# A change to a kernel

A Trainium2 kernel in raw Bass. Each change is traced through the code before it is run; then its result is given, and at the end why.

## The inputs

From the reference program:

~~~python
kernel_name = 'mk_macaron_d4_jaxref_r8_a52e1c'
~~~

The reference program's inputs, by name, type and shape:

~~~text
L0_attn_x: float32 [8, 256, 128]
L0_attn_w_qkv: float32 [128, 384]
L0_attn_w_out: float32 [128, 128]
L0_ffn_wqkv: float32 [2, 128, 1536]
L0_ffn_q_scale: float32 [2, 64]
L0_ffn_k_scale: float32 [2, 64]
L0_ffn_wo: float32 [2, 512, 128]
L0_ffn_ln_g: float32 [2, 128]
L0_ffn_ln_b: float32 [2, 128]
L0_ffn_w1: float32 [2, 128, 682]
L0_ffn_b1: float32 [2, 682]
L0_ffn_w2: float32 [2, 341, 128]
L0_ffn_b2: float32 [2, 128]
L1_attn_w_qkv: float32 [128, 384]
L1_attn_b_qkv: float32 [384]
L1_attn_w_out: float32 [128, 128]
L1_attn_b_out: float32 [128]
L1_ffn_W_fc: float32 [512, 128]
L1_ffn_W_proj: float32 [128, 512]
L2_attn_random_phases: float32 [128]
L2_attn_W_mag: float32 [128, 128]
L2_attn_b_mag: float32 [128]
L2_attn_W_q: float32 [128, 128]
L2_attn_b_q: float32 [128]
L2_attn_ln_g: float32 [512]
L2_attn_ln_b: float32 [512]
L2_attn_W1: float32 [256, 512]
L2_attn_b1: float32 [256]
L2_attn_W2: float32 [128, 256]
L2_attn_b2: float32 [128]
L2_ffn_W: float32 [128, 128]
L2_ffn_b: float32 [128]
L2_ffn_V_r: float32 [128, 32]
L2_ffn_C: float32 [128, 32]
L3_attn_gamma: float32 [128]
L3_attn_w_qkva: float32 [384, 128]
L3_ffn_ln1_g: float32 [128]
L3_ffn_ln1_b: float32 [128]
L3_ffn_ln2_g: float32 [128]
L3_ffn_ln2_b: float32 [128]
L3_ffn_mha_wq: float32 [2, 128, 16, 8]
L3_ffn_mha_bq: float32 [2, 16, 8]
L3_ffn_mha_wk: float32 [2, 128, 16, 8]
L3_ffn_mha_bk: float32 [2, 16, 8]
L3_ffn_mha_wv: float32 [2, 128, 16, 8]
L3_ffn_mha_bv: float32 [2, 16, 8]
L3_ffn_mha_wo: float32 [2, 16, 8, 128]
L3_ffn_mha_bo: float32 [2, 128]
L3_ffn_mha_rw: float32 [128, 2]
L3_ffn_mha_rb: float32 [2]
L3_ffn_ffn_rw: float32 [128, 8]
L3_ffn_ffn_rb: float32 [8]
L3_ffn_fw1: float32 [8, 128, 256]
L3_ffn_fw2: float32 [8, 256, 128]
~~~

## The kernel

This version passes the check below. Parts that the changes do not touch are left out, as marked.

~~~python
from contextlib import ExitStack
import numpy as np
import concourse.bass as bass
from concourse import mybir
F32 = mybir.dt.float32
BF16 = mybir.dt.bfloat16
U32 = mybir.dt.uint32
ALU = mybir.AluOpType
ACT = mybir.ActivationFunctionType
AXX = mybir.AxisListType.X
P = 128
BATCH, SEQ = 8, 256
TOKENS = BATCH * SEQ
CHUNK = 512
NCHUNK = TOKENS // CHUNK
PER = CHUNK // SEQ
# ... lines 17 to 24 left out
HEADS, KD = 16, P // 16
# ... lines 26 to 48 left out
PARTS, STACKS = 3, 4
# ... lines 50 to 65 left out
        self.sem, self.base = sem, base
# ... lines 67 to 70 left out
        self.eng, self.sem, self.n = eng, sem, 0
    def did(self, inst):
        inst.then_inc(self.sem, 1)
        self.n += 1
    def wait_ge(self):
        self.eng.wait_ge(self.sem, self.n)
# ... lines 77 to 79 left out
    def take(self, columns, rows=P):
        at = self.used
        self.used += columns
        assert self.used <= self.columns, (self.used, self.columns)
        return self.whole[0:rows, at:at + columns]
    def take_bf16(self, columns, rows=P):
# ... lines 86 to 92 left out
class Kern:
    def __init__(self, nc, ctx, ins, out):
# ... lines 95 to 107 left out
        self.ps = ctx.enter_context(nc.psum_tensor("ps", [P, BANKS, BANK], F32))
        self.scratch = nc.dram_tensor("scratch", (STACKS, 2 * (PARTS + 2), P, SEQ), BF16, kind="Internal").ap()
# ... lines 110 to 151 left out
    def wait_ge(self, eng, flag, n):
        if n > 0:
            eng.wait_ge(flag.sem, flag.at(n))
# ... lines 155 to 166 left out
class Norm(Stage):
    def __init__(self, k, src, dst, eps, sq, sd, scale=None, shift=None, centers=(0, 2, 4, 6), means=(1, 3, 5, 7), tag="norm"):
# ... lines 169 to 171 left out
        self.src, self.dst, self.eps, self.sq, self.sd, self.scale, self.shift = src, dst, eps, sq, sd, scale, shift
        self.centered, self.squared, self.summed = self.sig("centered", NCHUNK), self.sig("squared", NCHUNK), self.sig("summed", NCHUNK)
# ... lines 174 to 177 left out
    def wait_done(self, eng, c):
        self.wait_ge(eng, self.done, c + 1)
    def center(self, c):
        self.k.mm(self.k.ps[:, self.centers[c], :], self.k.K("center"), self.src[:, chunk(c)]).then_inc(self.centered.sem, 1)
    def mean(self, eng, c):
        self.wait_ge(eng, self.squared, c + 1)
        self.k.mm(self.k.ps[:, self.means[c], :], self.k.K("mean"), self.sq[:, chunk(c)]).then_inc(self.summed.sem, 1)
    def square(self, eng, c):
        self.wait_ge(eng, self.centered, c + 1)
        self.k.nc.scalar.activation(self.sq[:, chunk(c)], self.k.ps[:, self.centers[c], :], ACT.Square).then_inc(self.squared.sem, 1)
    def invert(self, eng, c):
        k, S, sd = self.k, self.k.nc.scalar, self.sd[:, chunk(c)]
        self.wait_ge(eng, self.summed, c + 1)
        S.activation(sd, k.ps[:, self.means[c], :], ACT.Ln, bias=k.C(self.eps)).then_inc(self.logged.sem, 1)
        self.wait_ge(eng, self.logged, c + 1)
        S.activation(sd, sd, ACT.Exp, scale=-0.5).then_inc(self.inverted.sem, 1)
    def finish(self, eng, ch, c):
        k, x, V, d = self.k, self.k.ps[:, self.centers[c], :], self.k.nc.vector, self.dst[:, chunk(c)]
# ... lines 196 to 203 left out
    def tensor(self, eng, src_ready=None):
# ... lines 205 to 218 left out
    def vector(self, eng, ch, each=None):
# ... lines 220 to 231 left out
class L0Norm(Stage):
# ... lines 233 to 238 left out
    def scalar(self, eng, ch):
# ... lines 240 to 243 left out
        n.invert(eng, 0)
        n.square(eng, 2)
        n.invert(eng, 1)
        n.square(eng, 3)
        n.invert(eng, 2)
# ... lines 249 to 254 stand in the diff
            self.attend.make_table(x)
        n.finish(eng, ch, 0)
        n.wait_done(eng, 0)
# ... lines 258 to 263 stand in the diff
    def __init__(self, k, l):
        super().__init__(k, "l0_attend")
        a = self.arena
        self.l, self.w = l, f"L0f{l}"
        self.H = [a.take(CHUNK) for _ in range(2)]
        self.tabs = [a.take(2 * SEQ).rearrange("p (t s) -> p t s", t=2) for _ in range(4)]
# ... lines 270 to 282 stand in the diff
        self.low_shifted, self.high_shifted = self.sig("low_shifted", C), self.sig("high_shifted", C)
        self.projected, self.squared, self.rotated, self.placed = (self.sig(n, N) for n in ("projected", "squared", "rotated", "placed"))
        self.norm_summed, self.norm_copied, self.columned = (self.sig(n, C) for n in ("norm_summed", "norm_copied", "columned"))
        self.rooted, self.rn_ready, self.mixed = (self.sig(n, k_) for n, k_ in (("rooted", C), ("rn_ready", C), ("mixed", 32 * BATCH)))
        self.clamped, self.logged = self.sig("clamped", C), self.sig("logged", C)
        self.widened, self.spread, self.normed = self.sig("widened", BATCH), self.sig("spread", BATCH), self.sig("normed", G)
        self.valued, self.v_copied = self.sig("valued", self.TILES * C), self.sig("v_copied", self.TILES * C)
        self.half_scored = self.sig("half_scored", G - self.PAIRED)
        self.scored, self.topped, self.weighed, self.o_copied = (self.sig(n, G) for n in ("scored", "topped", "weighed", "o_copied"))
        self.exped, self.inverted, self.scaled, self.turned, self.turn_copied = (
            self.sig(n, 2 * G) for n in ("exped", "inverted", "scaled", "turned", "turn_copied"))
        self.summed, self.added = self.sig("summed", BATCH), self.sig("added", BATCH)
    def steps(self):
        return range(-6, self.GROUPS + 3)
    def pair_at(self, G):
        return G + 6 if G + 6 < 4 * NCHUNK else None
    def value_at(self, G):
        return G + 3 if 1 <= G + 3 < 2 * BATCH else None
    def normed_at(self, G):
        return (G + 2) // 4 if G % 4 == 2 and 0 <= G + 2 < self.GROUPS else None
# ... lines 303 to 317 stand in the diff
    def batch_at(self, G):
        return (G - 4) // 2 if G >= 4 and G % 2 == 0 else None
    def live(self, G):
        return 0 <= G < self.GROUPS
# ... lines 322 to 348 stand in the diff
        o.then_inc(self.norm_summed.sem, 1)
    def score(self, eng, G):
# ... lines 351 to 358 stand in the diff
        for js in ((0, 1), (2, 3)) if self.late(G) else ((0, 1, 2, 3),):
            if js == (2, 3):
                o.then_inc(self.half_scored.sem, 1)
                self.wait_ge(eng, self.half_scored, G - self.PAIRED + 1)
            for x in range(2):
                for w in range(2):
# ... lines 365 to 371 stand in the diff
                    for w in range(2):
                        q0 = at + t * P + w * WINDOW
                        for j in js:
                            rows = slice(32 * j, 32 * j + 32)
                            kb = y[rows, 4 + 2 * g + half, at:at + SEQ]
                            o = mm(self.scores(G, j)[w * WINDOW:(w + 1) * WINDOW, t * P:(t + 1) * P], y[rows, 2 * g + half, q0:q0 + WINDOW],
                                   self.keys(kb, w) if t else kb[:, 0:P], start=False, stop=half == 1)
        o.then_inc(self.scored.sem, 1)
# ... lines 380 to 385 left out
    def all_scores(self, G):
        ps = self.k.ps
        if self.late(G):
            return ps[:, 2 * (G % 2):2 * (G % 2) + 2, :].rearrange("p x (y t s) -> p y x t s", y=2, t=2)
        return ps[:, 0:4, 0:SEQ].rearrange("p (y x) (t s) -> p y x t s", y=2, t=2)
# ... lines 391 to 394 left out
        G = q // 2 + 1
# ... lines 396 to 404 left out
    def turn(self, eng, q):
        k, G, p = self.k, q // 2, q % 2
# ... lines 407 to 414 left out
        else:
            self.wait_ge(eng, self.o_copied, G)
            self.wait_ge(eng, self.added, min((G - 1) // 2, self.OUT_AWAY))
# ... lines 418 to 420 left out
        o.then_inc(self.turned.sem, 1)
# ... lines 422 to 435 left out
    def sum_heads(self, eng, b):
        k = self.k
        self.wait_ge(eng, self.o_copied, 2 * b + 2 if b >= self.OUT_AWAY else 2 * b + 3)
        if b == self.OUT_AWAY:
            self.wait_ge(eng, self.normed, self.GROUPS)
        elif b > self.OUT_AWAY:
            self.wait_ge(eng, self.added, b)
        for j in range(4):
            o = k.mm(k.ps[:, self.out_bank(b), 0:SEQ], k.wp(self.w, "wo")[:, j * P:(j + 1) * P], self.oT[b % 2][:, j, :], start=j == 0, stop=j == 3)
        o.then_inc(self.summed.sem, 1)
    def tensor(self, eng, ch):
        k, ps = self.k, self.k.ps
        if self.r < DEPTH:
# ... lines 449 to 458 stand in the diff
            if self.batch_at(G) is not None:
                self.sum_heads(eng, self.batch_at(G))
            if G == self.GROUPS:
# ... lines 462 to 469 left out
            if c is not None:
                self.wait_ge(eng, self.norm_copied, c + 1)
# ... lines 472 to 481 stand in the diff
                self.project(eng, G, 1)
            if G == self.GROUPS:
                self.glu.norm.mean(eng, 1)
                self.wait_ge(eng, self.turn_copied, 2 * self.GROUPS - 1)
# ... lines 486 to 490 left out
            if G == self.GROUPS + 1:
                self.wait_ge(eng, self.turn_copied, 2 * self.GROUPS)
                self.glu.norm.mean(eng, 2)
    def center(self, eng, c):
        self.wait_ge(eng, self.exped, 2 * self.GROUPS if c else 2 * self.GROUPS - 2)
# ... lines 496 to 499 left out
    def shift_next(self, eng, c):
        self.wait_ge(eng, self.valued, self.TILES * NCHUNK)
        self.wait_ge(eng, self.rotated, self.BLOCKS * NCHUNK)
        self.wait_ge(eng, self.added, PER * (c + 1))
    def spread_norms(self, eng, c, b):
        k = self.k
        self.wait_ge(eng, self.widened, PER * c + b + 1)
        self.wait_ge(eng, self.clamped, c + 1)
        self.wait_ge(eng, self.normed, 2 * (PER * c + b))
        for g in range(2):
            for t in range(2):
                at, wide = g * SEQ + t * P, (2 * t + g) * P
                o = k.nc.tensor.transpose(k.ps[:, 7, at:at + P], self.wide[b][:, wide:wide + P], k.K("ident"))
        o.then_inc(self.spread.sem, 1)
    def exps(self, eng, G, p):
        k, S = self.k, self.k.nc.scalar
        b, g = G // 2, G % 2
        rn = self.rn[b // PER % 2]
        if p == 0:
            self.wait_ge(eng, self.topped, G + 1)
        self.wait_ge(eng, self.turned, 2 * (G - 2) + p + 1)
        for j in (2 * p, 2 * p + 1):
            for t in range(2):
                at = 2 * j + t
                o = S.activation(self.prob[G % 2][:, j, t, :], self.scores(G, j)[:, t * P:(t + 1) * P], ACT.Exp, bias=self.negm[G % 2][:, at:at + 1],
                                 scale=rn[:, 2 * (b % PER) + t, 4 * g + j:4 * g + j + 1], accum_out=self.total[G % 2][:, at:at + 1])
# ... lines 526 to 535 stand in the diff
        self.wait_ge(eng, self.valued, self.TILES * (c - 1))
        shift_scalar(self.k.nc.scalar, self.k.X0[:, chunk(c)], self.H[c % 2], slice(0, CHUNK)).then_inc(self.low_shifted.sem, 1)
    def scalar(self, eng, ch):
        k, ps, S = self.k, self.k.ps, self.k.nc.scalar
        S.preload_act_table_set("natural_log_exp_and_others")
        for G in self.steps():
            c = self.normed_at(G)
# ... lines 543 to 549 stand in the diff
                self.wait_ge(eng, self.clamped, c + 1)
# ... lines 551 to 558 stand in the diff
                self.glu.norm.invert(eng, 0)
                self.glu.norm.square(eng, 1)
            x = self.weighed_at(G)
            if x is not None:
# ... lines 563 to 565 left out
                S.activation(self.oT[b % 2][:, 2 * g:2 * g + 2, :], ps[:, 6, :].rearrange("p (j s) -> p j s", j=2), ACT.Copy).then_inc(self.o_copied.sem, 1)
# ... lines 567 to 570 left out
            if self.LAST <= G < self.GROUPS:
                self.shift_next(eng, G - self.LAST)
                self.glu.shift_low(G - self.LAST)
            if G == self.GROUPS - 1:
                self.glu.norm.square(eng, 0)
            if G == self.GROUPS + 1:
                self.glu.norm.square(eng, 2)
                self.glu.norm.invert(eng, 1)
# ... lines 579 to 586 stand in the diff
        tab = self.tabs[2 * (i // 4) + i % 2].unsqueeze(2).to_broadcast([P, 2, PER, SEQ])
        self.k.nc.vector.tensor_tensor(prod.rearrange("p t (b s) -> p t b s", b=PER), x, tab, ALU.mult).then_inc(self.rotated.sem, 1)
    def value_copy(self, eng, v):
        b = v // 2
        self.wait_ge(eng, self.valued, v + 1)
        self.wait_ge(eng, self.weighed, 2 * (b - 2))
        self.k.nc.vector.tensor_copy(self.va[b % 3][:, 2 * (v % 2), :], self.k.ps[:, self.value_bank(v), :]).then_inc(self.v_copied.sem, 1)
    def make_table(self, x):
        k, V, half = self.k, self.k.nc.vector, x % 2
# ... lines 596 to 599 left out
    def turn_copy(self, eng, q):
        self.wait_ge(eng, self.turned, q + 1)
        self.wait_ge(eng, self.weighed, (q - 4) // 2 + 1)
        self.k.nc.vector.tensor_copy(self.probT[q % 4].rearrange("p j t s -> p (j t s)"), self.k.ps[:, self.turn_bank(q), :]).then_inc(self.turn_copied.sem, 1)
    def invert(self, eng, ch, q):
        G, at = q // 2, q % 2 * 4
        self.wait_ge(eng, self.exped, q + 1)
        self.k.nc.vector.reciprocal(self.rinv[G % 2][:, at:at + 4], self.total[G % 2][:, at:at + 4]).then_inc(self.inverted.sem, 1)
    def shift_high(self, eng, c):
        self.wait_ge(eng, self.valued, self.TILES * (c - 1))
        dv, sv = seqs(self.H[c % 2][64:P, :]), seqs(self.k.X0[64:P, chunk(c)])
# ... lines 611 to 630 stand in the diff
            b = self.batch_at(G)
            if b is not None:
                bs = slice(b * SEQ, (b + 1) * SEQ)
# ... lines 634 to 642 stand in the diff
                self.value_copy(eng, self.value_at(G))
            if self.live(G - 1):
                self.turn_copy(eng, 2 * G - 1)
            if G == self.GROUPS:
                for x in range(2):
                    self.glu.norm.finish(eng, ch, x)
# ... lines 649 to 659 stand in the diff
            if self.pair_at(G) is not None:
                self.rotate(eng, G, 1)
            if self.shifted_at(G) is not None:
                self.shift_high(eng, self.shifted_at(G))
        self.wait_ge(eng, self.rn_ready, NCHUNK)
    def refine(self, eng, ch, c):
        V, rn, s, t = self.k.nc.vector, self.rn[c % 2], self.norms2, self.trial
        self.wait_ge(eng, self.rooted, c + 1)
        ch.did(V.scalar_tensor_tensor(t, s, -0.5, rn, ALU.mult, ALU.mult))
        ch.wait_ge()
        ch.did(V.tensor_tensor(t, t, rn, ALU.mult))
        ch.wait_ge()
        V.scalar_tensor_tensor(rn, t, 1.5, rn, ALU.add, ALU.mult).then_inc(self.rn_ready.sem, 1)
    def norm_keys(self, eng, c, b):
# ... lines 674 to 684 stand in the diff
        self.wait_ge(eng, self.scored, 4 * (c - 1) - (z % 2 == 0))
        G.tensor_tensor(y[:, i, :], first[:, 0, :], second[:, 1, :], ALU.add).then_inc(self.placed.sem, 1)
        G.tensor_tensor(y[:, i + 1, :], second[:, 0, :], first[:, 1, :], ALU.add).then_inc(self.placed.sem, 1)
    def scale(self, eng, q):
        G, p = q // 2, q % 2
        pr = self.prob[G % 2][:, 2 * p:2 * p + 2].rearrange("p j t s -> p (j t) s")
        rinv = self.rinv[G % 2][:, 4 * p:4 * p + 4].unsqueeze(2).to_broadcast([P, 4, P])
        self.wait_ge(eng, self.inverted, q + 1)
        self.k.nc.gpsimd.tensor_tensor(pr, pr, rinv, ALU.mult).then_inc(self.scaled.sem, 1)
    def widen(self, eng, c, b):
        self.wait_ge(eng, self.rn_ready, c + 1)
        self.wait_ge(eng, self.norm_summed, c + 1)
        wide = self.wide[b].rearrange("p (t h d) -> p t h d", t=2, d=32)
        rk = self.rn[c % 2][:, 2 * b:2 * b + 2, 8:16].unsqueeze(3).to_broadcast([P, 2, 8, 32])
        self.k.nc.gpsimd.tensor_copy(wide, rk).then_inc(self.widened.sem, 1)
# ... lines 700 to 707 left out
    def gpsimd(self, eng, ch):
        for G in self.steps():
# ... lines 710 to 721 stand in the diff
    def __init__(self, k, l, last):
        super().__init__(k, "l0_glu")
# ... lines 724 to 729 left out
        self.low_shifted, self.high_shifted = self.sig("low_shifted", NCHUNK), self.sig("high_shifted", NCHUNK)
        self.up, self.gelued, self.gated = (self.sig(n, 3 * NCHUNK) for n in ("up", "gelued", "gated"))
        self.down, self.added = self.sig("down", NCHUNK), self.sig("added", NCHUNK)
    def shift_low(self, c):
        shift_scalar(self.k.nc.scalar, self.k.X0, self.H2, chunk(c)).then_inc(self.low_shifted.sem, 1)
    def shift_high(self, c):
        shift_vector(self.k.nc.vector, self.k.X0, self.H2, chunk(c)).then_inc(self.high_shifted.sem, 1)
# ... lines 737 to 739 left out
    def tensor(self, eng, ch):
        k, ps, mm = self.k, self.k.ps, self.k.mm
# ... lines 742 to 752 left out
        for c in range(NCHUNK):
# ... lines 754 to 759 left out
            self.wait_ge(eng, self.added, c - 1)
# ... lines 761 to 763 left out
    def scalar(self, eng, ch):
        k, ps, S = self.k, self.k.ps, self.k.nc.scalar
        self.shift_low(3)
        for c in range(NCHUNK):
            for j, (at, n) in enumerate(HID_BLOCKS):
# ... lines 769 to 771 left out
                if u == 3:
                    S.preload_act_table_set("natural_log_exp_and_others")
                    self.norm.invert(eng, 3)
                if u == 8 and self.attend is not None:
# ... lines 776 to 785 stand in the diff
        self.norm.finish(eng, ch, 2)
        for u in range(3 * NCHUNK + 2):
# ... lines 788 to 790 left out
            if 7 <= u < 11 and self.attend is not None:
                self.wait_ge(eng, self.up, 6)
                self.norm.wait_ge(eng, self.norm.centered, 4)
                self.attend.make_table(u - 7)
# ... lines 795 to 800 stand in the diff
                self.wait_ge(eng, self.gelued, u + 1)
                V.scalar_tensor_tensor(self.hh[c % 2][0:n, j * CHUNK:(j + 1) * CHUNK], ps[0:n, 2 * (u % 2), :],
                                       k.C(f"L0_b1{self.l}_{j}")[0:n, :], self.g[u % 2][0:n, :], ALU.add, ALU.mult).then_inc(self.gated.sem, 1)
            c = (u - 4) // 3
            if c >= 0 and j == 1:
# ... lines 806 to 808 left out
                x.then_inc(self.added.sem, 1)
                if self.last:
                    self.wait_ge(eng, self.added, c + 1)
                    V.scalar_tensor_tensor(k.X[:, cs], k.X0[:, cs], 0.5, k.X[:, cs], ALU.mult, ALU.add)
class L0Scan(Stage):
# ... lines 814 to 823 left out
        self.keyed, self.added = self.sig("keyed", 2 * NCHUNK), self.sig("added", NCHUNK)
        self.weighed, self.out, self.done = self.sig("weighed", 2 * NCHUNK), self.sig("out", NCHUNK), self.sig("done", NCHUNK)
    def tensor(self, eng, ch):
        k, ps, mm = self.k, self.k.ps, self.k.mm
# ... lines 828 to 860 left out
        k, ps, S = self.k, self.k.ps, self.k.nc.scalar
# ... lines 862 to 869 left out
    def vector(self, eng, ch):
        k, ps, V = self.k, self.k.ps, self.k.nc.vector
# ... lines 872 to 875 left out
        for n in range(NCHUNK + 1):
            c = n - 1
            if c >= 0:
                k1, t2, cum = self.k1[:, chunk(c)], self.t2[:, chunk(c)], self.cum[:, chunk(c)]
                self.wait_ge(eng, self.added, c + 1)
# ... lines 881 to 892 left out
            if c >= 0:
                X = k.X[:, chunk(c)]
                self.wait_ge(eng, self.out, c + 1)
                V.tensor_tensor(X, X, ps[:, 6 + c % 2, :], ALU.add).then_inc(self.done.sem, 1)
    def gpsimd(self, eng, ch):
        G = self.k.nc.gpsimd
        for c in range(NCHUNK):
            self.wait_ge(eng, self.keyed, 2 * c + 2)
            G.tensor_tensor(self.kv[:, chunk(c)], self.k1[:, chunk(c)], self.t2[:, chunk(c)], ALU.add).then_inc(self.added.sem, 1)
class Spike(Stage):
# ... lines 903 to 911 left out
        self.up, self.relued, self.squared = (self.sig(n, 4 * NCHUNK) for n in ("up", "relued", "squared"))
        self.down, self.copied, self.added = (self.sig(n, NCHUNK) for n in ("down", "copied", "added"))
        self.spiked, self.counted = (self.sig(n, SPIKE_STEPS * NCHUNK) for n in ("spiked", "counted"))
    def tensor(self, eng, ch):
        k, ps, mm = self.k, self.k.ps, self.k.mm
# ... lines 917 to 922 left out
        for c in range(NCHUNK):
# ... lines 924 to 934 left out
            for j in range(4):
                self.wait_ge(eng, self.squared, 4 * c + j + 1)
# ... lines 937 to 945 left out
    def norm_tensor(self, eng, c, i):
# ... lines 947 to 949 left out
        for x, at in enumerate(((1, 4), (2, 4), (3, 2))):
            if (c, i) == at:
                self.wait_ge(eng, self.relued, 4 * NCHUNK)
                self.wait_ge(eng, self.copied, NCHUNK)
                self.wait_ge(eng, self.added, x + 1)
# ... lines 955 to 958 left out
    def count(self, eng, c):
        k = self.k
        self.norm.wait_done(eng, 3)
        self.wait_ge(eng, self.added, c - 1)
# ... lines 963 to 967 left out
    def scalar(self, eng, ch):
        k, ps, S = self.k, self.k.ps, self.k.nc.scalar
# ... lines 970 to 973 left out
        for c in range(NCHUNK):
# ... lines 975 to 977 left out
            for j in range(4):
# ... lines 979 to 982 left out
                S.activation(r, r, ACT.Square).then_inc(self.squared.sem, 1)
# ... lines 984 to 990 left out
        k, V = self.k, self.k.nc.vector
# ... lines 992 to 1019 left out
    def add(self, eng, c):
        k, X = self.k, self.k.X[:, chunk(c)]
        self.wait_ge(eng, self.counted, SPIKE_STEPS * (c + 1))
        k.nc.vector.scalar_tensor_tensor(X, k.ps[:, 6 + c % 2, :], 0.5 / SPIKE_STEPS, X, ALU.mult, ALU.add).then_inc(self.added.sem, 1)
class SmallHeads(Stage):
    PAIRS, QUADS, LAG = HEADS // 2, HEADS // 4, 25
    STACKS, ROWS = STACKS, KD * len(SLOTS)
# ... lines 1027 to 1042 left out
        self.mx = [a.take(2 * HEADS).rearrange("p (t h) -> p t h", t=2) for _ in range(2)]
# ... lines 1044 to 1051 left out
        self.scale = float(1.0 / np.sqrt(np.float32(KD)))
# ... lines 1053 to 1055 left out
        self.projected, self.biased, self.low = (self.sig(n, U) for n in ("projected", "biased", "low"))
        self.valued, self.v_copied = self.sig("valued", U), self.sig("v_copied", U)
        self.scored, self.topped = self.sig("scored", H * U), self.sig("topped", H * U)
# ... lines 1059 to 1061 left out
        self.raw_copied, self.turned, self.scaled, self.turned_again, self.ctx_copied = (
            self.sig(n, U) for n in ("raw_copied", "turned", "scaled", "turned_again", "ctx_copied"))
        self.summed, self.added = self.sig("summed", BATCH), self.sig("added", BATCH)
# ... lines 1065 to 1069 left out
    def steps(self):
        for s in range(-2 * HEADS, HEADS * (self.units + 2) + 14):
            yield s, s // HEADS, s % HEADS
    def pair_at(self, s):
        g = (s - self.LAG) // 2
        return g if s % 2 and 0 <= g < self.PAIRS * self.units else None
# ... lines 1076 to 1081 left out
        return steps.index(t) if self.next is not None and t in steps else None
# ... lines 1083 to 1094 left out
    def wait_out(self, eng, u):
        self.wait_ge(eng, self.added, (u + 1) // self.members)
    def project(self, eng, u):
# ... lines 1098 to 1102 left out
        o.then_inc(self.projected.sem, 1)
    def bias(self, eng, u):
        k = self.k
        self.wait_ge(eng, self.projected, u + 1)
# ... lines 1107 to 1110 left out
    def heads_tensor(self, eng):
        k_, ps, mm, T, U = self.k, self.k.ps, self.k.mm, self.k.nc.tensor, self.units
        for s, k, i in self.steps():
# ... lines 1114 to 1133 left out
            if i == 5 and self.is_unit(u):
# ... lines 1135 to 1141 left out
                o.then_inc(self.turned.sem, 1)
# ... lines 1143 to 1159 left out
            if self.is_unit(k):
                e, q, kk = i % 2, self.q[k % self.STACKS], self.kk[k % self.STACKS]
                rows = slice(64 * e, 64 * e + self.ROWS)
# ... lines 1163 to 1165 left out
                self.wait_ge(eng, self.topped, s - 2)
# ... lines 1167 to 1169 left out
                o.then_inc(self.scored.sem, 1)
            g = self.pair_at(s)
            if g is not None:
# ... lines 1173 to 1178 left out
                for t, (st, cnt, at) in enumerate(((0, SEQ, 0), (SEQ - self.n1, self.n1, SEQ))):
                    for e in range(2):
                        rows = slice(64 * e, 64 * e + self.ROWS + PARTS)
# ... lines 1182 to 1202 left out
            if c is not None:
                n = self.next.norm
                self.wait_ge(eng, self.topped, HEADS * U)
                self.wait_ge(eng, self.added, PER * (c + 1))
# ... lines 1207 to 1211 left out
    def heads_scalar(self, eng):
        k_, ps, S = self.k, self.k.ps, self.k.nc.scalar
        for s, k, i in self.steps():
# ... lines 1215 to 1238 left out
            if g is not None:
                both = SEQ + self.n1
                self.wait_ge(eng, self.weighed, (g - 4) // 2 + 1)
                for e in range(2):
                    self.wait_ge(eng, self.shifted, 2 * g + e + 1)
                    S.activation(self.pt[g % 4][:, e, 0:both], ps[:, self.shifted_bank(2 * g + e), 0:both], ACT.Exp, scale=self.scale).then_inc(self.exped.sem, 1)
# ... lines 1245 to 1258 left out
    def heads_vector(self, eng, ch):
        ps, V = self.k.ps, self.k.nc.vector
        for s, k, i in self.steps():
            u = k - 3
            if i == 5 and self.is_unit(u):
                self.wait_ge(eng, self.turned, u + 1)
                rows = ps[:, 7, :].rearrange("p (a d) -> p a d", d=32)[:, :, 0:2 * (KD + 1)].rearrange("p a (j d) -> p a j d", j=2)
# ... lines 1266 to 1270 left out
            if self.is_unit(k):
# ... lines 1272 to 1275 left out
                mx = self.mx[k % 2][:, :, at:at + 1]
# ... lines 1277 to 1293 left out
    def heads_gpsimd(self, eng, ch):
        G, U = self.k.nc.gpsimd, self.units
        for s, k, i in self.steps():
# ... lines 1297 to 1302 left out
            if i == 0 and self.is_unit(u):
                mx, parts = self.mx[u % 2], self.mx_parts[u % 2]
                self.wait_ge(eng, self.topped, HEADS * (u + 1))
                self.wait_ge(eng, self.mx_turned, u - 1)
                mx = mx.rearrange("p t (e g) -> p (t e) g", e=2)
# ... lines 1308 to 1331 left out
    def sync(self, eng):
        U = self.units
        for k in range(-2, U + 1):
# ... lines 1335 to 1342 left out
            if self.is_unit(u):
# ... lines 1344 to 1356 left out
                rows = scratch.rearrange("a (r e g) s -> e (a r) (g s)", g=self.PAIRS, e=2)
# ... lines 1358 to 1374 left out
        G = self.k.nc.gpsimd
# ... lines 1376 to 1383 left out
class L1Attend(SmallHeads):
# ... lines 1385 to 1440 left out
    def out_vector(self, b):
        X = self.k.X[:, b * SEQ:(b + 1) * SEQ]
# ... lines 1443 to 1454 left out
        k, ps, mm = self.k, self.k.ps, self.k.mm
# ... lines 1456 to 1471 left out
        k, ps, S = self.k, self.k.ps, self.k.nc.scalar
# ... lines 1473 to 1486 left out
        k, V = self.k, self.k.nc.vector
# ... lines 1488 to 1500 left out
class L2Attend(Stage):
# ... lines 1502 to 1508 left out
        self.phi, self.cphi, self.sphi, self.kq, self.rq = (a.take(SEQ) for _ in range(5))
# ... lines 1510 to 1513 left out
        self.sq, self.cq, self.cross = ([a.take(n) for _ in range(2)] for _ in range(3))
# ... lines 1515 to 1518 left out
        self.reduced, self.turned, self.sined = (self.sig(x, N + 1) for x in ("reduced", "turned", "sined"))
# ... lines 1520 to 1525 left out
        self.centred, self.squared = self.sig("centred", 4 * N), self.sig("squared", 4 * N)
        self.hidden, self.steadied, self.gelued = (self.sig(x, 2 * N) for x in ("hidden", "steadied", "gelued"))
    def tensor(self, eng, ch):
        k, ps, mm = self.k, self.k.ps, self.k.mm
# ... lines 1530 to 1575 left out
        S = self.k.nc.scalar
# ... lines 1577 to 1580 left out
        S.activation(cos_out, cos_out, ACT.Sin, bias=self.quarter, scale=-1.0).then_inc(self.sined.sem, 1)
    def scalar(self, eng, ch):
        k, ps, S = self.k, self.k.ps, self.k.nc.scalar
# ... lines 1584 to 1619 left out
        V = self.k.nc.vector
# ... lines 1621 to 1632 left out
        k, V = self.k, self.k.nc.vector
# ... lines 1634 to 1640 left out
        V, mag = self.k.nc.vector, self.mag[:, chunk(n)]
# ... lines 1642 to 1647 left out
        V, x = self.k.nc.vector, self.k.X[:, chunk(c)]
        self.wait_ge(eng, self.down, c + 1)
        V.scalar_tensor_tensor(x, self.k.ps[:, 4 + 2 * (c % 2), :], self.k.C("L2_b2"), x, ALU.add, ALU.add).then_inc(self.added.sem, 1)
    def vector(self, eng, ch):
        k, ps, V = self.k, self.k.ps, self.k.nc.vector
# ... lines 1653 to 1674 left out
        for n in range(NCHUNK + 1):
# ... lines 1676 to 1683 left out
            if n < NCHUNK:
                sq, cq = self.sq[n % 2], self.cq[n % 2]
# ... lines 1686 to 1716 left out
        G = self.k.nc.gpsimd
# ... lines 1718 to 1738 left out
        self.h, self.sq, self.sd = (a.take(TOKENS) for _ in range(3))
# ... lines 1740 to 1743 left out
        (self.squared, self.summed, self.clamped, self.logged, self.rooted, self.scaled, self.projected, self.gated, self.opened, self.held) = (
            self.sig(x, N) for x in ("squared", "summed", "clamped", "logged", "rooted", "scaled", "projected", "gated", "opened", "held"))
    def tensor(self, eng, ch):
        k, ps, mm = self.k, self.k.ps, self.k.mm
# ... lines 1748 to 1759 left out
        k, ps, S = self.k, self.k.ps, self.k.nc.scalar
# ... lines 1761 to 1774 left out
        k, ps, V = self.k, self.k.ps, self.k.nc.vector
# ... lines 1776 to 1800 left out
class Router:
    def __init__(self, stage, n, lo, e, probs, rep, mean, small):
        self.s, self.n, self.lo, self.e, self.probs, self.rep, self.mean, self.small = stage, n, lo, e, probs, rep, mean, small
# ... lines 1804 to 1817 left out
    def vector(self, eng, ch):
        s, k, V, e, mx = self.s, self.s.k, self.s.k.nc.vector, self.e, self.small
# ... lines 1820 to 1849 left out
        mean, small, self.bop = (a.take(BATCH) for _ in range(3))
# ... lines 1851 to 1912 left out
        k, V = self.k, self.k.nc.vector
# ... lines 1914 to 1964 left out
        mean, self.small = (a.take(BATCH) for _ in range(2))
# ... lines 1966 to 1977 left out
        self.added, self.merged = self.sig("added", BATCH), self.sig("merged", BATCH)
# ... lines 1979 to 2302 left out
~~~

## The check

Each version is built for the chip and then run in the instruction-level simulator with its race detector on. The run must end, and the outputs must be finite and agree with the reference within bounds. A version can fail by a data race, a semaphore race, a deadlock, NaN or inf, wrong values, a read of memory that it has not written, or a refusal by the build. The simulator fills memory that was never written with NaN and refuses most reads of bytes that still belong to an earlier tile. The race detector takes semaphore waits and drains, with what follows from them, as order. Queue order serves between TensorE's matmuls and transposes, except in the row-tile case below; on another engine it does not order a compute instruction's write after an earlier compute instruction's read, whatever the distance. It also counts as data races, when nothing orders them, two engines on one PSUM bank and 32-partition quadrant, reads included; two matmuls from different row tiles of one tiling mode into one bank and quadrant; and two Pool instructions in which different Q7 cores both read or both write the same 16 partitions, the cores being counted from each operand's start partition. A wait on an engine's compute instruction covers its earlier compute instructions. Most reads of SBUF or PSUM bytes last written under another tensor's name are refused, padding included.

## Change 1, to the kernel above

~~~diff
--- before.py
+++ after.py
@@ -249,6 +249,8 @@
         n.wait_done(eng, 0)
         self.attend.shift_low(eng, 0)
         n.invert(eng, 3)
+        n.wait_done(eng, 1)
+        self.attend.shift_low(eng, 1)
     def vector(self, eng, ch):
         n = self.norm
         for x in range(4):
@@ -258,6 +260,8 @@
         self.attend.shift_high(eng, 0)
         for c in range(1, NCHUNK):
             n.finish(eng, ch, c)
+            if c == 2:
+                self.attend.shift_high(eng, 1)
 class L0Attend(Stage):
     GROUPS, BLOCKS, TILES, OUT_AWAY, LATE, PAIRED, LAST = 2 * BATCH, 8, 4, 5, 10, 13, 13
     glu = None
@@ -270,13 +274,16 @@
         self.y = [a.take(self.BLOCKS * CHUNK).rearrange("p (i s) -> p i s", i=self.BLOCKS) for _ in range(2)]
         self.prod = [a.take(2 * CHUNK).rearrange("p (t s) -> p t s", t=2) for _ in range(3)]
         self.sq = [a.take(CHUNK) for _ in range(self.BLOCKS)]
-        small = self.sq[4].rearrange("p (z x m) -> p z x m", x=4, m=16)
-        self.sums, self.norms2, self.trial, self.wide = self.sq[5], small[:, 0], small[:, 1], self.sq[6:8]
+        small = self.sq[0].rearrange("p (z x m) -> p z x m", x=4, m=16)
+        self.sums, self.norms2, self.trial, self.wide = self.sq[1], small[:, 0], small[:, 1], self.sq[2:4]
         self.va = [a.take(3 * INNER).rearrange("p (x c) -> p x c", x=3) for _ in range(3)]
         self.prob = [a.take(4 * SEQ).rearrange("p (j t s) -> p j t s", j=4, t=2) for _ in range(2)]
-        self.probT = [a.take(2 * SEQ).rearrange("p (j t s) -> p j t s", j=2, t=2) for _ in range(4)]
+        turned = a.take(8 * SEQ)
+        self.probT = [turned[:, 2 * x * SEQ:2 * (x + 1) * SEQ].rearrange("p (j t s) -> p j t s", j=2, t=2) for x in range(4)]
         self.oT = [a.take(4 * SEQ).rearrange("p (j s) -> p j s", j=4) for _ in range(2)]
-        self.spare = self.prob[1].rearrange("p j t s -> p (j t s)").rearrange("p (t s) -> p t s", t=2)
+        flat = [x.rearrange("p j t s -> p (j t s)") for x in self.prob] + [x.rearrange("p j s -> p (j s)") for x in self.oT] + [turned[:, 0:4 * SEQ]]
+        prob0, prob1, out0, out1, turn0 = (x.rearrange("p (t s) -> p t s", t=2) for x in flat)
+        self.first_prod = [self.prod[0], self.prod[1], prob0, prob1, out0, out1, self.prod[2], turn0]
         self.rn = [a.take(64).rearrange("p (x m) -> p x m", x=4) for _ in range(2)]
         self.mx, self.negm, self.total, self.rinv = ([a.take(8) for _ in range(2)] for _ in range(4))
         C, N, G = NCHUNK, self.BLOCKS * NCHUNK, self.GROUPS
@@ -303,15 +310,17 @@
     def keyed_at(self, G, b):
         return self.normed_at(G - 1 - b)
     def shifted_at(self, G):
-        return (G + 7) // 4 if G % 4 == 1 and (G + 7) // 4 < NCHUNK else None
+        return (G + 7) // 4 if G > 0 and G % 4 == 1 and (G + 7) // 4 < NCHUNK else None
+    def block(self, n):
+        return (n + 4) % self.BLOCKS
     def block_bank(self, n):
-        return n % 4 if n < self.BLOCKS else 4 + (n // 2 + 1 + n % 2) % 2
+        return (7, 4, 5, 6, 0, 1, 2, 3)[n] if n < self.BLOCKS else 4 + (n // 2 + 1 + n % 2) % 2
     def value_bank(self, v):
         return 4 + (v + 1) % 2
     def prod_at(self, n):
         if n < self.BLOCKS:
-            return (self.prod + [self.spare])[n % 4], 2 * ((n - 4) // 2 + 1)
-        return self.prod[(n + 1) % 3], 2 * ((n - 3) // 2 + 1)
+            return self.first_prod[n], 0
+        return self.prod[(n + 1) % 3], (2, 2, 8)[n - 8] if n < 11 else 2 * ((n - 3) // 2 + 1)
     def read(self, eng, n):
         self.wait_ge(eng, self.squared, min(n, self.BLOCKS * NCHUNK))
         self.wait_ge(eng, self.rotated, min(n, self.BLOCKS * NCHUNK))
@@ -322,27 +331,25 @@
     def project(self, eng, G, second):
         k, z = self.k, self.pair_at(G)
         n = 2 * z + second
-        c, i = n // self.BLOCKS, n % self.BLOCKS
-        if i == 0:
+        c, i = n // self.BLOCKS, self.block(n)
+        if n % self.BLOCKS == 0:
             self.wait_ge(eng, self.low_shifted, c + 1)
             self.wait_ge(eng, self.high_shifted, c + 1)
-        if n < self.BLOCKS:
-            self.read(eng, n - 3)
-        else:
+        if n >= self.BLOCKS:
             self.read(eng, n - (2 if second else 0))
             self.wait_ge(eng, self.v_copied, z - 2 if second else z - 3)
         k.mm(k.ps[:, self.block_bank(n), :], k.wp(self.w, "qkv")[:, i * P:(i + 1) * P], self.H[c % 2]).then_inc(self.projected.sem, 1)
     def value(self, eng, v):
         k = self.k
         c, at = v // self.TILES, v % self.TILES * P
-        if v > 1:
-            self.read(eng, 2 * v + 5)
+        self.read(eng, 2 * v + 5 if v > 1 else 3)
         self.wait_ge(eng, self.v_copied, v - 1)
         k.mm(k.ps[:, self.value_bank(v), :], self.H[c % 2][:, at:at + P], k.wp(self.w, "qkv")[:, 2 * INNER:3 * INNER]).then_inc(self.valued.sem, 1)
     def norm_sums(self, eng, c):
         k = self.k
         self.wait_ge(eng, self.squared, self.BLOCKS * (c + 1))
         self.wait_ge(eng, self.normed, 4 * c)
+        self.wait_ge(eng, self.rotated, 1)
         for half in range(2):
             for m in range(4):
                 o = k.mm(k.ps[32 * m:32 * m + 32, 7, :], k.K("headsum"), self.sq[2 * m + half], start=half == 0, stop=half == 1)
@@ -351,8 +358,8 @@
         k, mm = self.k, self.k.mm
         b, g, at = G // 2, G % 2, G // 2 % PER * SEQ
         y = self.y[b // PER % 2]
-        if G < 2:
-            self.wait_ge(eng, self.normed, G + 1)
+        if G == 0:
+            self.read(eng, self.BLOCKS)
         if self.r == 0 and G == 0:
             eng.wait_ge(k.ready, 1)
         self.wait_ge(eng, self.exped, 2 * (G - 1 if self.late(G) and self.late(G - 1) else G))
@@ -365,7 +372,7 @@
                     for j in js:
                         rows = slice(32 * j, 32 * j + 32)
                         mm(self.scores(G, j)[w * WINDOW:(w + 1) * WINDOW], k.shifted[x][rows], k.local[x][rows, 3 * WINDOW * w:3 * WINDOW * w + SEQ], start=x == 0, stop=False)
-            self.wait_ge(eng, self.placed, self.BLOCKS * (b // PER) + 4)
+            self.wait_ge(eng, self.placed, self.BLOCKS * (b // PER) + (8 if g else 6))
             self.wait_ge(eng, self.normed, G + 1)
             for t in range(2):
                 for half in range(2):
@@ -449,10 +456,10 @@
             eng.wait_ge(k.loaded[self.w], 16)
         for G in self.steps():
             c = self.normed_at(G)
-            if self.live(G):
+            if G > 0 and self.live(G):
                 self.score(eng, G)
             for x in range(2):
-                if self.keyed_at(G, x) is not None:
+                if self.keyed_at(G, x) is not None and (G, x) != (-1, 0):
                     self.spread_norms(eng, self.keyed_at(G, x), x)
             if G >= self.LAST and self.weighed_at(G) is not None:
                 self.weigh(eng, self.weighed_at(G))
@@ -472,10 +479,14 @@
                 for x in range(4):
                     o = k.nc.tensor.transpose(ps[:, 7, x * P:(x + 1) * P], self.sums[:, x * P:(x + 1) * P], k.K("ident"))
                 o.then_inc(self.columned.sem, 1)
+            if G == -1:
+                self.score(eng, 0)
             if self.live(G - 1):
                 self.turn(eng, 2 * G - 2)
             if self.pair_at(G) is not None:
                 self.project(eng, G, 0)
+            if G == -2:
+                self.spread_norms(eng, 0, 0)
             if self.live(G - 1):
                 self.turn(eng, 2 * G - 1)
             if self.pair_at(G) is not None:
@@ -526,10 +537,13 @@
         o.then_inc(self.exped.sem, 1)
     def square(self, eng, G, second):
         n = 2 * self.pair_at(G) + second
-        c, i = n // self.BLOCKS, n % self.BLOCKS
-        self.wait_ge(eng, self.rotated, n + 1)
+        c, i = n // self.BLOCKS, self.block(n)
+        if n < self.BLOCKS:
+            self.wait_ge(eng, self.projected, n + 1)
+        else:
+            self.wait_ge(eng, self.rotated, n + 1)
         self.wait_ge(eng, self.norm_summed, c)
-        if i >= 4:
+        if i < 4:
             self.wait_ge(eng, self.spread, PER * c)
         self.k.nc.scalar.activation(self.sq[i], self.k.ps[:, self.block_bank(n), :], ACT.Square).then_inc(self.squared.sem, 1)
     def shift_low(self, eng, c):
@@ -543,7 +557,7 @@
             if c is not None:
                 self.wait_ge(eng, self.norm_summed, c + 1)
                 S.activation(self.sums, ps[:, 7, :], ACT.Copy).then_inc(self.norm_copied.sem, 1)
-            if self.live(G):
+            if G > 0 and self.live(G):
                 self.exps(eng, G, 0)
             if c is not None:
                 rn = self.rn[c % 2]
@@ -551,8 +565,11 @@
                 S.activation(rn, self.norms2, ACT.Ln, bias=k.C("zero")).then_inc(self.logged.sem, 1)
                 self.wait_ge(eng, self.logged, c + 1)
                 S.activation(rn, rn, ACT.Exp, scale=-0.5).then_inc(self.rooted.sem, 1)
-            if self.live(G):
+            if G > 0 and self.live(G):
                 self.exps(eng, G, 1)
+            if G == -1:
+                for p in range(2):
+                    self.exps(eng, 0, p)
             if self.pair_at(G) is not None:
                 self.square(eng, G, 0)
             if G == self.GROUPS:
@@ -579,8 +596,11 @@
                 self.glu.norm.invert(eng, 2)
     def rotate(self, eng, G, second):
         n = 2 * self.pair_at(G) + second
-        i = n % self.BLOCKS
-        self.wait_ge(eng, self.projected, n + 1)
+        i = self.block(n)
+        if n < self.BLOCKS:
+            self.wait_ge(eng, self.squared, n + 1)
+        else:
+            self.wait_ge(eng, self.projected, n + 1)
         prod, placed = self.prod_at(n)
         self.wait_ge(eng, self.placed, placed)
         x = self.k.ps[:, self.block_bank(n), :].rearrange("p (b s) -> p b s", b=PER).unsqueeze(1).to_broadcast([P, 2, PER, SEQ])
@@ -611,20 +631,42 @@
         V = self.k.nc.vector
         V.memset(dv[:, :, 0:1], 0.0)
         V.tensor_copy(dv[:, :, 1:SEQ], sv[:, :, 0:SEQ - 1]).then_inc(self.high_shifted.sem, 1)
+    def top(self, eng, ch, G):
+        V, b, g = self.k.nc.vector, G // 2, G % 2
+        rq = self.rn[b // PER % 2][:, 2 * (b % PER):2 * (b % PER) + 2, 4 * g:4 * g + 4].rearrange("p t j -> p j t")
+        self.wait_ge(eng, self.scored, G + 1)
+        ch.did(V.tensor_reduce(self.mx[G % 2].rearrange("p (y x t) -> p y x t", y=2, x=2), self.all_scores(G), AXX, ALU.max))
+        ch.wait_ge()
+        V.scalar_tensor_tensor(self.negm[G % 2].rearrange("p (j t) -> p j t", t=2), self.mx[G % 2].rearrange("p (j t) -> p j t", t=2), -1.0, rq,
+                               ALU.mult, ALU.mult).then_inc(self.topped.sem, 1)
+    def clamp(self, eng, c):
+        rows = self.k.ps[:, 7, :].rearrange("p (x m d) -> p x m d", x=4, m=4)[:, :, :, 0:4]
+        self.wait_ge(eng, self.columned, c + 1)
+        self.k.nc.vector.tensor_scalar(self.norms2.rearrange("p x (m d) -> p x m d", m=4), rows, 1e-24, None, ALU.max).then_inc(self.clamped.sem, 1)
+    def vector_ahead(self, eng, ch):
+        for G in range(-6, -2):
+            self.rotate(eng, G, 0)
+            self.rotate(eng, G, 1)
+        self.clamp(eng, 0)
+        self.value_copy(eng, 0)
+        self.value_copy(eng, 1)
+        self.refine(eng, ch, 0)
+        self.rotate(eng, -2, 0)
+        self.norm_keys(eng, 0, 0)
+        self.rotate(eng, -2, 1)
+        self.value_copy(eng, 2)
+        self.top(eng, ch, 0)
+        self.rotate(eng, -1, 0)
+        self.invert(eng, ch, 0)
+        self.rotate(eng, -1, 1)
+        self.invert(eng, ch, 1)
     def vector(self, eng, ch):
         k, ps, V, l = self.k, self.k.ps, self.k.nc.vector, self.l
-        for G in self.steps():
+        self.vector_ahead(eng, ch)
+        for G in range(self.GROUPS + 3):
             c = self.normed_at(G)
-            if G == -2:
-                self.value_copy(eng, 0)
-            if self.live(G):
-                b, g = G // 2, G % 2
-                rq = self.rn[b // PER % 2][:, 2 * (b % PER):2 * (b % PER) + 2, 4 * g:4 * g + 4].rearrange("p t j -> p j t")
-                self.wait_ge(eng, self.scored, G + 1)
-                ch.did(V.tensor_reduce(self.mx[G % 2].rearrange("p (y x t) -> p y x t", y=2, x=2), self.all_scores(G), AXX, ALU.max))
-                ch.wait_ge()
-                V.scalar_tensor_tensor(self.negm[G % 2].rearrange("p (j t) -> p j t", t=2), self.mx[G % 2].rearrange("p (j t) -> p j t", t=2), -1.0, rq,
-                                       ALU.mult, ALU.mult).then_inc(self.topped.sem, 1)
+            if G and self.live(G):
+                self.top(eng, ch, G)
             if self.LAST <= G < self.GROUPS:
                 self.shift_next(eng, G - self.LAST)
                 self.glu.shift_high(G - self.LAST)
@@ -634,9 +676,7 @@
                 self.wait_ge(eng, self.summed, b + 1)
                 V.tensor_tensor(k.X0[:, bs], k.X0[:, bs], ps[:, self.out_bank(b), 0:SEQ], ALU.add).then_inc(self.added.sem, 1)
             if c is not None:
-                rows = ps[:, 7, :].rearrange("p (x m d) -> p x m d", x=4, m=4)[:, :, :, 0:4]
-                self.wait_ge(eng, self.columned, c + 1)
-                V.tensor_scalar(self.norms2.rearrange("p x (m d) -> p x m d", m=4), rows, 1e-24, None, ALU.max).then_inc(self.clamped.sem, 1)
+                self.clamp(eng, c)
             if self.live(G - 1):
                 self.turn_copy(eng, 2 * G - 2)
             if self.value_at(G) is not None:
@@ -649,11 +689,11 @@
             for x in range(2):
                 if self.keyed_at(G, x) is not None:
                     self.norm_keys(eng, self.keyed_at(G, x), x)
-            if self.live(G):
+            if G and self.live(G):
                 self.invert(eng, ch, 2 * G)
             if self.pair_at(G) is not None:
                 self.rotate(eng, G, 0)
-            if self.live(G):
+            if G and self.live(G):
                 self.invert(eng, ch, 2 * G + 1)
             if c is not None:
                 self.refine(eng, ch, c)
@@ -674,11 +714,11 @@
         for g in range(2):
             kb = self.y[c % 2][:, 4 + 2 * g:6 + 2 * g, b * SEQ:(b + 1) * SEQ]
             self.wait_ge(eng, self.spread, PER * c + b + 1)
-            self.wait_ge(eng, self.placed, self.BLOCKS * (c + 1))
+            self.wait_ge(eng, self.placed, self.BLOCKS * c + 4)
             sp = self.k.ps[:, 7, g * SEQ:(g + 1) * SEQ].unsqueeze(1).to_broadcast([P, 2, SEQ])
             self.k.nc.vector.tensor_tensor(kb, kb, sp, ALU.mult).then_inc(self.normed.sem, 1)
     def place(self, eng, z):
-        G, c, i = self.k.nc.gpsimd, z // 4, 2 * (z % 4)
+        G, c, i = self.k.nc.gpsimd, z // 4, self.block(2 * z)
         first, second = self.prod_at(2 * z)[0], self.prod_at(2 * z + 1)[0]
         y = self.y[c % 2]
         self.wait_ge(eng, self.rotated, 2 * z + 2)
@@ -710,12 +750,17 @@
             c = self.normed_at(G)
             if c is not None:
                 self.widen(eng, c, 0)
-            if self.live(G):
+            if G == -2:
+                self.place(eng, 3)
+            if G == -1:
+                self.scale(eng, 0)
+                self.scale(eng, 1)
+            if G > 0 and self.live(G):
                 self.scale(eng, 2 * G)
                 self.scale(eng, 2 * G + 1)
             if c is not None:
                 self.widen(eng, c, 1)
-            if self.pair_at(G) is not None:
+            if self.pair_at(G) is not None and G != -3:
                 self.place(eng, self.pair_at(G))
 class L0Glu(Stage):
     attend = None
@@ -776,10 +821,15 @@
                     self.wait_ge(eng, self.added, 1)
                     self.norm.wait_ge(eng, self.norm.centered, 4)
                     self.attend.shift_low(eng, 0)
+                if u == 11 and self.attend is not None:
+                    self.wait_ge(eng, self.added, 2)
+                    self.attend.shift_low(eng, 1)
                 self.wait_ge(eng, self.up, u + 1)
                 self.wait_ge(eng, self.gated, u - 1)
                 S.activation(self.g[u % 2][0:n, :], ps[0:n, 2 * (u % 2) + 1, :], ACT.Gelu,
                              bias=k.C(f"L0_b1{self.l}_{3 + j}")[0:n, :]).then_inc(self.gelued.sem, 1)
+        if self.attend is not None:
+            S.preload_act_table_set("natural_log_exp_and_others")
     def vector(self, eng, ch):
         k, ps, V = self.k, self.k.ps, self.k.nc.vector
         self.shift_high(3)
@@ -795,6 +845,9 @@
             if u == 11 and self.attend is not None:
                 self.wait_ge(eng, self.added, 1)
                 self.attend.shift_high(eng, 0)
+            if u == 12 and self.attend is not None:
+                self.wait_ge(eng, self.added, 2)
+                self.attend.shift_high(eng, 1)
             if c < NCHUNK:
                 at, n = HID_BLOCKS[j]
                 self.wait_ge(eng, self.down, c - 1)
~~~

### Trace

1. Hunks in diff order.
- L0Norm: `shift_low(1)` and `shift_high(1)` now fill `H[1]`.
- Init: small buffers move from `sq[4..7]` to `sq[0..3]`; `first_prod` has eight buffers over `prod`, `prob`, `oT` and `turned`.
- `shifted_at` drops c=1; `block(n)` puts K blocks first; first-chunk banks become 7,4,5,6,0,1,2,3; `prod_at` changes.
- `project`, `value`, `norm_sums`, `score`: waits change.
- PE, scalar, vector and Pool: group 0 runs at step -1, `spread_norms(0,0)` at -2, `place(3)` at -2.
- `square` and `rotate`: the order flips for n<8.
- L0Glu: `shift_low(1)` at u=11, `shift_high(1)` at u=12, and an extra table preload.

2. Block order. n=0..3 give i=4..7 and n=4..7 give i=0..3. `place` z=0,1,2,3 writes y at 4, 6, 0, 2. `norm_keys` needs y[4..7] and waits placed 8c+4. Score g=0 reads y[0,1,4,5] and waits 8c+6; g=1 reads y[2,3,6,7] and waits 8c+8. For reuse, even z replaces only g=0 blocks, whose last reader is group 4(c-1)-2, and `scored` 4(c-1)-1 covers it. These counts agree.

3. Products. n=0..7 use eight distinct 1024-column buffers. n=8 and n=9 reuse prod[0] and prod[1] after placed 2 (z=0). n=10 reuses prod[2], last used by n=6, and waits 8 (z=3). n=11 reuses n=8's buffer: 2*((11-3)//2+1)=10, which is z=4. n=12 gives 10, n=13 gives 12. All cover their readers.

4. Do the borrowed buffers clash with real owners? `exps(0)` writes prob[0], n=2's product read by z=1; `topped` 1 follows `scored` 1, which follows placed 6. prob[1] is first written by its owner in `exps(1)`. oT is held by z=2, also inside placed 6. turn0 is read by `place(3)`; score(1) waits placed 8 on PE before `turn`, and `turn_copy` waits `turned`. Closed.

5. Small buffers. `sums`, `norms2` and `wide` now lie in sq[1], sq[0] and sq[2:4]. Their writers follow `norm_summed`, directly or through `columned`. Chunk 1 overwrites i=4..7 first, waiting `norm_summed` 1; n=12..15 have i<4 and wait spread 2, behind refine and widen. In general n=8c+4 is at step 4c-4, where PE issues `spread_norms(c-1,1)` earlier. No cycle.

6. Banks. Value 0 uses bank 5 (n=2) and value 1 uses bank 4 (n=1); both `read` 3. n=8 uses bank 5: read 8, v_copied 1. n=9 uses bank 4: v_copied 2. n=10 uses bank 4: read 10. n=11 uses bank 5: read 9, v_copied 3. Value 2 in bank 5 reads 9; value 3 in bank 4 reads 11. `norm_sums(0)` takes bank 7 after squared 8 and rotated 1. Score 0 takes banks 0..3 after `read(8)`. The flipped square/rotate order still chains the two readers of one bank: rotate waits squared n+1. The Trainium skill's PSUM page counts read against read as a collision on bank and quadrant, and this wait prevents it.

7. Deadlock, run by hand. Step -2 on PE: sums, transposes, project 8, spread(0,0), project 9. Vector: clamp 0, copies 0 and 1, refine, rotate 8, norm_keys(0,0), rotate 9. Spread waits widened 1, from Pool after rn_ready 1; refine comes before. `place(3)` follows `widen(0,0)` and needs rotated 8, already met. Project 9 needs v_copied 2, met before refine. Square 8 comes after `rooted`. Step -1: value 2 needs squared 9 and rotated 9; score 0 needs normed 1; top, then exps; project 10 needs squared 10, issued by scalar before exps; rotate 10 needs placed 8; invert 0; `scale(0)`. Rotate 11 needs project 11, whose v_copied 3 precedes top. Step 0 runs spread(0,1) with normed 2, then `norm_keys(0,1)`. Everything advances. The calls of `value(0)` and `value(1)` are left out, but project 9's wait requires them earlier.

8. Shift counts. `shifted_at` gives c=2 at G=1 and c=3 at G=5, so with the two early calls each signal reaches 4. In glu, vector increments `added` at u=4 and u=7, so scalar's wait for 2 at u=11 is met. `centered` 4 was waited at u=8 on scalar and at u=7 on vector. H[1] lies between H[0] and the tables; the glu layout is left out.

9. L0Norm vector has `n.finish(eng, ch, c)` then `shift_high(1)` at c=2 with no explicit `wait_done`. Is the read of X0 chunk 1 after Vector's own write ordered? The Trainium skill's VectorE page says the pipeline drain is not enough for this. The call comes after `finish(2)`; a wait on its own `ch` step would cover `finish(1)`. The interior of `finish` is left out, so only its `ch` argument points to that. This stays the main risk.

10. Are the banks free on stage entry? For n<8 only the shift signals are waited, and bank 7 may be read by the preceding stage. The old code also wrote bank 2 for n=2 with nothing but those signals, which default norm banks would make race with `finish(1)` if stages were not joined. The boundary code is left out. The added preload at glu's end is useful only ahead of a joining wait. Nothing printed contradicts a join.

11. Same-engine reads in new places. `top(0)` reads rn, written by refine without `ch`, after `ch.wait_ge()` on the later reduce, so it is covered. `invert` waits `exped`; refine reads norms2 after `rooted`, behind `clamped`. Operands stay legal: Pool handles SBUF only, and `turned` has the same total size as the four old takes.

12. No printed line gives a certain failure. The riskiest new accesses are `shift_high(1)` after `finish(2)` and the first projections into banks 4..7. The first rests on the chain inside `finish`, the second on the stage boundary; if either is missing, a data race is met first. `self.read(eng, self.BLOCKS)` before score 0 covers the reuse of banks 0..3, as the read 8 of project 8 already does. The forecast is a pass, with a data race as the alternative.

Verdict before the run: it passes the check (chance of passing: 68 in 100).

### Result

The version failed with a data race.

~~~text
RaceCondition: Single-core race (core 0)
READ(stream) without proper synchronization with prior op WRITE(stream) which is DVE instruction #12, but this READ is only synchronized with DVE instructions through #9.
Prior Instruction I-19915 : DVE TensorTensor wait:S[norm_inverted]>=2 out=[dt.float32@stream_set+512:[[2048, 128], [1, 512]]] in=[dt.float32@ps_set+1024:[[4096, 128], [1, 512]], dt.float32@arena_set+5632:[[29440, 128], [1, 512]]] op=AluOpType.mult  update:S[norm_done]++1
Current Instruction I-19919 : DVE TensorCopy out=[dt.float32@arena_set+1884673:[[29440, 64], [256, 2], [1, 255]]] in=[dt.float32@stream_set+131584:[[2048, 64], [256, 2], [1, 255]]]  update:S[high_shifted]++1
~~~

## Trying a fix

Step 9 found this fault: I-19915 is `finish(1)` raising `norm_done`, and I-19919 is the copy of `shift_high(eng, 1)`. The read is synchronized through DVE #9, whereas the write is #12. The call needs a wait for `done` at 2, immediately before it.

~~~diff
--- before.py
+++ after.py
@@ -262,4 +262,5 @@
             n.finish(eng, ch, c)
             if c == 2:
+                n.wait_done(eng, 1)
                 self.attend.shift_high(eng, 1)
 class L0Attend(Stage):
~~~

`wait_done(eng, 1)` waits for `norm_done` at 2, which is the write named in the message, so the copy is ordered. `finish(1)` and `finish(2)` are already issued, so no deadlock arises and no count changes. The glu counterpart already waits for `added` 2. The remaining risk is a fault hidden later, in the stage boundary, the borrowed product buffers or the early group 0; the printed waits appear to cover those. Chance of passing: 85 in 100.

The patched version passed the check.

The run confirms that with `n.wait_done(eng, 1)` the patched version passes the check; it was not run on a chip. The patch cures the missing order. It gives up only freedom for the memset and the copy of `shift_high(eng, 1)`, and for what follows them on Vector, to start before the writer completes: `finish(2)` is still issued first, and `H[1]` is still filled early. No other printed place needs mending: the scalar twin waits for `done` 2, and both early `L0Glu` calls wait for `added` 2.

## Why change 1 failed

The rule comes from the check's account of order: on DVE, queue position does not order a read after a write, so a wait or a drain, or what follows from one, must cover the writer. The added call brings none of its own. `self.wait_ge(eng, self.valued, self.TILES * (c - 1))` asks for 0 at c=1, and `wait_ge` emits nothing unless `n > 0`.

Before the change, `shifted_at(-3)` gave c=1, so this copy was issued inside the attend stage, after the norm stage; its order likely came from the stage boundary, which is left out.

Harm on a chip is unlikely. The Trainium skill's VectorE page measured stale same-engine reads, but says one intervening DVE op removes them; here `finish(2)` and `V.memset` intervene. By its held-instruction model, the memset's output starting at partition 64, after outputs at partition 0, would also wait for every earlier Vector instruction. So, as far as the page's measurements and model go, only the checker objects.

The trace in hindsight. Step 9 reached the exact pair and then let it go. It assumed that "a wait on its own `ch` step would cover `finish(1)`", inferring such a wait from the `ch` argument alone, and step 12 turned that into a pass.

Printed code pointed the other way. The passing code places `n.wait_done(eng, 0)` between `n.finish(eng, ch, 0)` and `shift_high(eng, 0)`. The same change adds `n.wait_done(eng, 1)` before the scalar `shift_low(eng, 1)`, but nothing before the Vector twin. `Norm` defaults to `scale=None, shift=None`, so `finish` may be one multiply with no `ch` step, which fits the reported write. The step also never evaluated the wait inside `shift_high` at c=1.

Step 10 left the stage boundary open and read the added preload in `L0Glu` as a hint of a joining wait. A table preload gives no evidence of ordering. No run reported a race there, and the patched version passes with those first projections as they are.

To carry over. When a change adds a read of data that an earlier instruction of the same engine wrote, on any engine but TensorE, evaluate each wait at the new index (one for 0 vanishes) and require a wait or a drain, direct or through a chain, that covers the writer. An argument such as `ch`, or other work of that engine between the two, is not such an order for this checker.
